# A change to a kernel

A Trainium2 kernel in raw Bass. Each change is traced through the code before it is run; then its result is given, and at the end why.

## The inputs

From the reference program:

~~~python
kernel_name = 'mk_recurrent_d1_jaxref_r8_aba9d5'
~~~

The reference program's inputs, by name, type and shape:

~~~text
L0_attn_x: float32 [4, 512, 128]
L0_attn_Wq: float32 [128, 128]
L0_attn_bq: float32 [128]
L0_attn_Wl: float32 [128, 32]
L0_attn_bl: float32 [32]
L0_attn_Wk: float32 [32, 128]
L0_attn_bk: float32 [128]
L0_attn_Wv: float32 [32, 128]
L0_attn_bv: float32 [128]
L0_attn_Wo: float32 [128, 128]
L0_attn_bo: float32 [128]
L0_ffn_Wqkv: float32 [6, 128, 3072]
L0_ffn_q_scale: float32 [6, 64]
L0_ffn_k_scale: float32 [6, 64]
L0_ffn_Wo: float32 [6, 1024, 128]
L0_ffn_ln_g: float32 [6, 128]
L0_ffn_ln_b: float32 [6, 128]
L0_ffn_W1: float32 [6, 128, 682]
L0_ffn_b1: float32 [6, 682]
L0_ffn_W2: float32 [6, 341, 128]
L0_ffn_b2: float32 [6, 128]
~~~

## The kernel

This version passes the check below. Parts that the changes do not touch are left out, as marked.

~~~python
import concourse.bass as bass
from concourse import mybir
from contextlib import ExitStack
import numpy as np
B, S, D = 4, 512, 128
T = B * S
NT = T // 128
H = 16
DH = D // H
LAT = D // 4
DEPTH = 6
HD = 64
INNER = H * HD
PAIRS = INNER // 128
W = 32
NW = S // W
HID = int(D * 4 * 2 / 3)
HT = HID // 128
TAIL = HID - HT * 128
HN = HT + 1
NU = B * HN
NPAR = 5 + 2 * HN
NEG = -1e30
def gated_stack_kernel(nc, x, wq0, wl0, wk0, wv0, vec0, wog0, qkv, wo, par, w1, w2,
                       rot, mask, const, out):
    f32, bf16 = mybir.dt.float32, mybir.dt.bfloat16
    ALU, ACT, AX = mybir.AluOpType, mybir.ActivationFunctionType, mybir.AxisListType
    ds = bass.ds
    ctx = ExitStack()
    with ctx:
        def sb(name, shape, dt=f32):
            return ctx.enter_context(nc.sbuf_tensor(name, shape, dt))
        def sem(name):
            return ctx.enter_context(nc.semaphore(name))
        xT = sb("xT", [128, T])
        xs = sb("xs", [128, B, S])
        rot_sb = sb("rot_sb", [128, 4, S])
# ... lines 38 to 48 left out
        par_all = sb("par_all", [128, DEPTH * NPAR])
        par_sb = sb("par_sb", [128, NPAR])
        w1_sb = sb("w1_sb", [128, 2 * HID])
        w2_sb = sb("w2_sb", [128, HN, 128])
        big = sb("big", [128, 18 * T])
        def region(n, k=1):
            return big[:, n * T:(n + k) * T]
        qE, kE, uq, uk, xsw, qr, kr, sqq, sqk, P0, P1, oT = (region(n) for n in range(12))
        V = [region(12).rearrange("p (w c) -> p w c", c=128), region(13).rearrange("p (w c) -> p w c", c=128)]
        xsw = xsw.rearrange("p (w c) -> p w c", c=128)
        P = (P0, P1)
        Pv = [t.rearrange("p (h w c) -> p h w c", h=2, c=64) for t in P]
        PD = region(14, 4).rearrange("p (h w s b l) -> p h w s b l", h=2, s=2, b=B, l=W)
        rq_row = sb("rq_row", [128, 2, NW + 1, W])
        mx_row = sb("mx_row", [128, 2, NW + 1, W])
        dn_row = sb("dn_row", [128, 2, NW + 1, W])
        ss_t = sb("ss_t", [128, NW, 32])
        rn = sb("rn", [128, 4, NW])
        SKEW = NW + 2
        red = sb("red", [128, 2, 2 * SKEW])
        rsum = sb("rsum", [128, 2, 2 * SKEW])
        rk8 = sb("rk8", [128, 2, NW])
        mx = sb("mx", [128, 2, NW])
        dn = sb("dn", [128, 2, NW])
        rd = sb("rd", [128, 2, NW])
        xc, xsq, xn = region(0), region(1), region(2)
        gel = region(4).rearrange("p (s t) -> p s t", s=4)
        hid = region(7, 2)[:, 0:2 * HN * 512].rearrange("p (a j t) -> p a j t", a=2, j=HN)
        rstd_sb = region(10)[:, 0:512]
        x_n = region(10).rearrange("p (n d) -> p n d", d=D)
        gate, fin = region(0), region(1)
        x_in = region(17).rearrange("p (n d) -> p n d", d=D)
        s_new = region(17)
        sT, x_tok = region(12), region(13).rearrange("p (n d) -> p n d", d=D)
        mask_f = region(11)[:, 0:1024]
        qst = [region(n, 2).bitcast(bf16).rearrange("p (h t) -> p h t", h=H) for n in (0, 4)]
        kst = [region(n, 2).bitcast(bf16).rearrange("p (h t) -> p h t", h=H) for n in (2, 6)]
        PT = [region(n, 2).rearrange("p (c k t) -> p c k t", c=4, k=2) for n in (8, 10, 12)]
        V32 = region(14).rearrange("p (k h c) -> p k h c", k=4, c=32)
        l0 = region(15)
        qf, kf, raw, rden = (l0[:, 512 * n:512 * n + 512] for n in range(4))
        onorm = region(16).rearrange("p (g t) -> p g t", g=4)
        pieces = rot_sb[:].rearrange("p a t -> p (a t)")[:, 0:1536].bitcast(bf16).rearrange("p (a c t) -> p a c t", a=2, c=3)
        latA = sb("latA", [64, 512])
# ... lines 93 to 98 left out
        rstd0, var0, var0t = sb("rstd0", [128, NT]), sb("var0", [128, NT]), sb("var0t", [128, NT])
        ssg, ssw = sb("ssg", [128, 4, NW]), sb("ssw", [128, 4 * NW])
        varw = sb("varw", [128, NT, 32])
        rawT, rq0 = varw, var0
# ... lines 103 to 108 left out
        s_dram = nc.dram_tensor("scored_out", [128, T], f32, kind="Internal").ap()
        scratch = nc.dram_tensor("piece_scratch", [2, 3, 128, 512], bf16, kind="Internal").ap()
        X = ctx.enter_context(nc.psum_tensor("X", [128, 2048], f32))
        Y = ctx.enter_context(nc.psum_tensor("Y", [128, 2048], f32))
        def pairs(t, h):
            a = t[:, h]
            return bass.AP(a.tensor, a.offset, [list(a.ap[0]), [W, NW], [1, 2 * W]])
        def bank(t, n, k=1):
            return t[:, 512 * n:512 * (n + k)]
        ld_x, ld_c, ld_w0 = [sem(f"ld_x{q}") for q in range(4)], sem("ld_c"), sem("ld_w0")
        init_v, init_p = sem("init_v"), sem("init_p")
        i_var, i_rstd, i_xn, i_tr, i_xT = (sem(n) for n in ("i_var", "i_rstd", "i_xn", "i_tr", "i_xT"))
        dv = sem("dv")
        a_q, a_lat, a_latA, a_k, a_vmm, a_pc, a_v, a_qf, a_kf = (
            sem(n) for n in ("a_q", "a_lat", "a_latA", "a_k", "a_vmm", "a_pc", "a_v", "a_qf", "a_kf"))
        a_scr, a_st, a_s, a_mx, a_mp, a_mt, a_mr, a_mrow = (
            sem(n) for n in ("a_scr", "a_st", "a_s", "a_mx", "a_mp", "a_mt", "a_mr", "a_mrow"))
        a_rT = sem("a_rT")
        a_sT, a_exp, a_pv, a_raw, a_den, a_rec, a_on, a_acc, a_out = (
            sem(n) for n in ("a_sT", "a_exp", "a_pv", "a_raw", "a_den", "a_rec", "a_on", "a_acc", "a_out"))
        ld_qkv, ld_wo, ld_rot, rot_ok = sem("ld_qkv"), sem("ld_wo"), sem("ld_rot"), sem("rot_ok")
        s_saved, ld_end, pd_zero, pd_ok, sq_ok, xs_zero = (sem(n) for n in ("s_saved", "ld_end", "pd_zero", "pd_ok", "sq_ok", "xs_zero"))
        xs_ok, xsw_ok, par_ok = sem("xs_ok"), sem("xsw_ok"), sem("par_ok")
        p_mm, p_ev = sem("p_mm"), sem("p_ev")
        v_mm, v_ev = sem("v_mm"), sem("v_ev")
        ss_mm, ss_tr, rn_ok, rq_ok, m_ok = (sem(n) for n in ("ss_mm", "ss_tr", "rn_ok", "rq_ok", "m_ok"))
        u_ok, c_ok, sh_ok, r_ok = (sem(n) for n in ("u_ok", "c_ok", "sh_ok", "r_ok"))
        s_mm, s_rd, s_sub, e_ok, d_ok, pn_ok = (sem(n) for n in ("s_mm", "s_rd", "s_sub", "e_ok", "d_ok", "pn_ok"))
        o_mm, o_ev, y_mm, y_add = (sem(n) for n in ("o_mm", "o_ev", "y_mm", "y_add"))
        ld_w = sem("ld_w")
        c_mm, c_ev, var_mm, var_ev, rs_ok, rb_mm, t_ok, xn_ok = (
            sem(n) for n in ("c_mm", "c_ev", "var_mm", "var_ev", "rs_ok", "rb_mm", "t_ok", "xn_ok"))
        h_mm, g_ok, h_ok, z_mm, z_add = (sem(n) for n in ("h_mm", "g_ok", "h_ok", "z_mm", "z_add"))
        f_g, f_p, f_tr, f_o, st = (sem(n) for n in ("f_g", "f_p", "f_tr", "f_o", "st"))
        rs, vr = sem("rs"), sem("vr")
        sm, lo, po = sem("sm"), sem("lo"), sem("po")
        passed = sem("passed")
        block = ctx.enter_context(nc.Block())
        BESIDE = 20
        AHEAD = 32 - BESIDE
        top_slots = (bank(X, 0, 2), bank(X, 2, 2), bank(Y, 0, 2))
        def stand(eng):
            eng.sem_inc(passed, 1)
        @block.sync
        def _(sp):
# ... lines 154 to 189 left out
            sp.wait_ge(a_out, B + 1)
            sp.dma_start(s_dram, s_new).then_inc(s_saved, 16)
            def next_qkv(it):
                sp.wait_ge(v_mm, 4 * it + 4)
                stand(sp)
                sp.dma_start(slab[:], qkv[it + 1]).then_inc(ld_qkv, 16)
            def next_wo(it):
                sp.wait_ge(y_mm, 4 * it + 4)
                stand(sp)
                sp.dma_start(wo_sb[:], wo[it + 1]).then_inc(ld_wo, 16)
            with sp.Fori(0, DEPTH - 1) as L:
# ... lines 201 to 205 left out
                sp.wait_ge(r_ok, 2 * PAIRS * L + 2 * PAIRS)
                stand(sp)
                sp.dma_start(rot_sb[:], rot.rearrange("p (a t) -> p a t", a=4)).then_inc(ld_rot, 16)
                next_wo(L * PAIRS + PAIRS - 2)
                next_wo(L * PAIRS + PAIRS - 1)
                sp.wait_ge(z_mm, 4 * L + 4)
                stand(sp)
                sp.dma_start(w1_sb[:], w1[L + 1]).then_inc(ld_w, 16)
                sp.dma_start(w2_sb[:, 0:HT, :],
# ... lines 215 to 223 left out
            sp.wait_ge(y_mm, 4 * DEPTH * PAIRS)
            sp.wait_ge(s_saved, 16)
            sp.dma_start(sT, s_dram).then_inc(ld_end, 16)
            sp.dma_start(x_tok, xv).then_inc(ld_end, 16)
            ov = out.rearrange("(n p) d -> p n d", p=128)
            for q in range(4):
# ... lines 230 to 233 left out
        def _(pe):
            def mm(o, l, r, start=True, stop=True, **k):
                return pe.matmul(o, l, r, start=start, stop=stop, **k)
            pe.wait_ge(ld_c, 48)
            pe.wait_ge(init_v, 7)
            for n in range(NT):
                pe.wait_ge(i_xn, n + 1)
                pe.transpose(Y[:, n * 128:n * 128 + 128], x_n[:, n, :], ident).then_inc(i_tr, 1)
            pe.wait_ge(ld_w0, 96)
            pe.wait_ge(i_xT, 4)
            pe.sem_inc(a_sT, 64)
            pe.sem_inc(s_mm, 2)
            pe.sem_inc(o_mm, 1)
            def l0_qk(b):
                xb = xT[:, ds(b * S, S)]
                mm(bank(Y, 0), wq0_sb[:], xb).then_inc(a_q, 1)
                mm(bank(Y, 1)[0:LAT], wl0_sb[:], xb).then_inc(a_lat, 1)
                pe.wait_ge(a_latA, b + 1)
                pe.wait_ge(a_qf, b + 1)
                mm(bank(Y, 0), wk0_sb[:], latA[0:LAT, :]).then_inc(a_k, 1)
            def l0_v(b):
                for k in range(4):
                    i = mm(bank(Y, 2)[:, 128 * k:128 * k + 128], latA[0:LAT + 1, 128 * k:128 * k + 128], wv0_sb[:])
                i.then_inc(a_vmm, 1)
            def l0_top(b, par, n):
                h, q = n // 4, n % 4
                if n == 0:
                    pe.wait_ge(a_kf, b + 1)
                    pe.wait_ge(a_st, 192 * b + 192)
                if n >= 2:
                    pe.wait_ge(a_mx, 64 * b + n - 1)
                mm(bank(Y, n % 2), qst[par][0:72, h, 128 * q:128 * q + 128], kst[par][0:72, h, :]).then_inc(a_s, 1)
            def l0_top2(b, par, m, first):
                if m == 0:
                    pe.wait_ge(a_kf, b + 1)
                    pe.wait_ge(a_st, 192 * b + 192)
                if m >= 3:
                    pe.wait_ge(a_mx, 64 * b + 2 * m - 4)
                for n in (2 * m, 2 * m + 1):
                    h, q = n // 4, n % 4
                    mm(top_slots[(m - first) % 3][:, 512 * (n % 2):512 * (n % 2) + 512],
                       qst[par][0:72, h, 128 * q:128 * q + 128], kst[par][0:72, h, :]).then_inc(a_s, 1)
            def l0_rows(b):
                pe.wait_ge(a_mp, b + 1)
                stand(pe)
                for q in range(4):
                    i = pe.transpose(bank(Y, 0).bitcast(bf16)[0:48, 128 * q:128 * q + 128],
                                     mpc[:, q].rearrange("p c h -> p (c h)"), identb[:])
                i.then_inc(a_mt, 1)
                pe.wait_ge(a_mr, b + 1)
# ... lines 284 to 297 left out
            def l0_unit(b, par, lot, c):
                if lot == 0 and c == 0:
                    pe.wait_ge(a_mrow, 48 * b + 48)
                h, n = 4 * (lot // 2) + c, 4 * lot + c
                if n >= 2:
                    pe.wait_ge(a_exp, 32 * b + n - 1)
                for k in range(2):
                    t = 2 * (lot % 2) + k
                    i = mm(bank(X, 2 * (n % 2) + k), kst[par][0:99, h, 128 * t:128 * t + 128], qst[par][0:99, h, :])
                i.then_inc(a_sT, 1)
                if c % 2 and lot:
                    l0_pv(b, lot - 1, c // 2)
            def l0_out(b, g):
                pe.wait_ge(a_on, 4 * b + g + 1)
                if g == 0:
                    pe.wait_ge(a_out, b + 1)
                i = mm(bank(Y, 3), wog_sb[:, g, :], onorm[:, g, :], start=g == 0, stop=g == 3)
                if g == 3:
                    i.then_inc(a_acc, 1)
# ... lines 317 to 346 left out
            YB = (1, 2, 3, 0)
            def project(it, t, ns=range(4)):
                if t == 0:
                    pe.wait_ge(ld_qkv, 16 * it + 16)
                for n in ns:
                    b = YB[n]
                    if t == 0:
                        pe.wait_ge(y_add, 4 * it + n + 1)
                    else:
                        pe.wait_ge(p_ev, 8 * it + n + 1)
                    mm(bank(Y, b), slab[:, t, :], xs[:, b, :]).then_inc(p_mm, 1)
            def project_v(it):
                for w in range(NW):
                    if w % 4 == 0:
                        pe.wait_ge(p_ev, 8 * it + 5 + (3, 0, 1, 2)[w // 4])
                    i = mm(Y[:, 128 * w:128 * w + 128], xsw[:, w, :], slab[:, 2, :])
                    if w % 4 == 3:
                        i.then_inc(v_mm, 1)
            def norms(it):
                pe.wait_ge(v_ev, 4 * it + 1)
                pe.wait_ge(sq_ok, 2 * it + 2)
                for t in range(2):
                    for b in range(B):
                        i = mm(bank(Y, 0)[32 * b:32 * b + 32], headsum[:, t, :], (sqq, sqk)[t][:, S * b:S * b + S],
                               start=t == 0, stop=t == 1)
                i.then_inc(ss_mm, 1)
            BESIDE_S = {(0, 7): (0, 3)}
            def scores(it, beside=False):
                pe.wait_ge(o_ev, 4 * it + 4)
                for n in range(4):
                    mm(bank(X, n), identb[:], mask_sb[:, 512 * (n % 2):512 * (n % 2) + 512])
                pe.wait_ge(r_ok, 2 * it + 2)
                stand(pe)
                for h in range(2):
                    for w in range(NW):
                        n = 2 * W if w < NW - 1 else W
                        for b in range(B):
                            i = mm(X[32 * b:32 * b + 32, 1024 * h + 64 * w:1024 * h + 64 * w + n],
                                   kr[64 * h:64 * h + 64, S * b + W * w:S * b + W * w + W],
                                   qr[64 * h:64 * h + 64, S * b + W * w:S * b + W * w + n],
                                   start=False, stop=True, skip_group_check=True)
                        if beside and (h, w) in BESIDE_S:
                            t, n = BESIDE_S[h, w]
                            project(it + 1, t, (n,))
                    i.then_inc(s_mm, 1)
            def outputs(it, par, step):
                pe.wait_ge(s_rd, 2 * step + 2)
                pe.wait_ge(v_ev, 4 * it + 4)
                pe.wait_ge(pd_ok, 4 * it + 4)
                for w in range(NW):
                    bank_end = w % 4 == 3
                    parts = ((0, 1), (1, 2)) if bank_end else ((0, 2),)
                    for a, e in parts if w < NW - 1 else ((0, 1),):
                        c = 128 * (w + a)
                        for h in range(2):
                            i = mm(X[64 * h:64 * h + 64, c:c + 128 * (e - a)], V[par][:, w, 64 * h:64 * h + 64],
                                   PD[:, h, w, a:e].rearrange("p s b l -> p (s b l)"),
                                   start=w == 0 or a == 1, stop=w % 4 == 3 and a == 0, skip_group_check=True)
                        if bank_end and a == 0:
                            i.then_inc(o_mm, 1)
            def out_project(it, next_in_banks):
                pe.wait_ge(ld_wo, 16 * it + 16)
                for n, b in enumerate(YB):
                    pe.wait_ge(o_ev, 4 * it + n + 9)
                    pe.wait_ge(y_add, 4 * it + n + 9)
                    if next_in_banks:
                        pe.wait_ge(v_ev, 4 * it + 9 + b)
                        if b == 0:
                            pe.wait_ge(ss_tr, it + 3)
                    mm(bank(Y, b), wo_sb[:], oT[:, S * n:S * n + S]).then_inc(y_mm, 1)
            with pe.Fori(0, DEPTH) as L:
                pe.wait_ge(xs_ok, 4 * L + 2)
# ... lines 419 to 423 left out
                def start(it):
                    pe.wait_ge(ss_tr, it + 1)
                    pe.wait_ge(v_ev, 4 * it + 4)
                def step(it, par):
                    pe.wait_ge(s_rd, 2 * it)
                    start(it)
                    project(it + 1, 0, range(3))
                    scores(it, True)
                    project(it + 1, 1, range(0, 4))
                    outputs(it - 1, 1 - par, it)
                    project_v(it + 1)
                    norms(it + 1)
                    out_project(it - 1, True)
                it = L * PAIRS
                start(it)
# ... lines 439 to 454 left out
                for b in range(B):
                    mm(bank(Y, b), centre, xs[:, b, :]).then_inc(c_mm, 1)
                pe.wait_ge(o_ev, 4 * PAIRS * L + 4 * PAIRS + 8)
                for b in range(B):
# ... lines 459 to 462 left out
                for b in range(B):
                    mm(bank(Y, b), pickrow[32 * b:32 * b + 32, :], rstd_sb[32 * b:32 * b + 32, :]).then_inc(rb_mm, 1)
                slots = (bank(X, 0, 2), bank(X, 2, 2), bank(Y, 0, 2))
                pe.wait_ge(ld_w, 48 * L + 48)
                pe.wait_ge(t_ok, 4 * L + 4)
                def down(b):
                    if b >= 2:
                        pe.wait_ge(z_add, 4 * L + b + 3)
                    for j in range(HN):
                        pe.wait_ge(h_ok, NU * L + HN * b + j + 1)
                        k = 128 if j < HT else TAIL
                        i = mm(bank(Y, 2 + b % 2), w2_sb[0:k, j, :], hid[0:k, b % 2, j, :], start=j == 0, stop=j == HT)
                    i.then_inc(z_mm, 1)
                for b in range(B):
                    pe.wait_ge(xn_ok, 4 * L + b + 1)
                    for j in range(HN):
# ... lines 479 to 483 left out
                        mm(s[0:m, 0:512], w1_sb[:, 128 * j:128 * j + m], xn[:, S * b:S * b + S])
                        mm(s[0:m, 512:1024], w1_sb[:, HID + 128 * j:HID + 128 * j + m], xn[:, S * b:S * b + S]).then_inc(h_mm, 1)
                        if j == 1 and b:
                            down(b - 1)
# ... lines 488 to 494 left out
        def _(act):
            def copy(o, i):
                return act.activation(o, i, ACT.Copy)
            act.sem_inc(o_ev, 8)
            act.sem_inc(a_out, 1)
            for q in range(4):
                act.wait_ge(i_tr, 4 * q + 4)
                copy(xT[:, S * q:S * q + S], bank(Y, q)).then_inc(i_xT, 1)
            act.wait_ge(ld_w0, 96)
            act.wait_ge(init_p, 9)
            def l0_latent(b):
                act.wait_ge(a_lat, b + 1)
                act.activation(latA[0:LAT, :], bank(Y, 1)[0:LAT], ACT.Identity,
                               bias=vec0_sb[0:LAT, 3:4]).then_inc(a_latA, 1)
            def l0_exps(b):
                for lot in range(8):
                    if lot >= 3:
                        act.wait_ge(a_pv, 8 * b + lot - 2)
                    for c in range(4):
                        n = 4 * lot + c
                        act.wait_ge(a_sT, 32 * b + n + 65)
                        act.activation(PT[lot % 3][:, c], bank(X, 2 * (n % 2), 2).rearrange("p (k t) -> p k t", k=2),
                                       ACT.Exp).then_inc(a_exp, 1)
                act.wait_ge(a_acc, b + 1)
                act.activation(s_new[:, ds(b * S, S)], bank(Y, 3), ACT.Identity, bias=vec0_sb[:, 2:3]).then_inc(a_out, 1)
# ... lines 520 to 524 left out
            def project(it, t, ns=range(4), first=False):
                if not first and ns[0] == 0:
                    act.wait_ge(u_ok, 2 * it + t - 1)
                    act.wait_ge(c_ok, 2 * it + t - 1)
                for n in ns:
                    b = (1, 2, 3, 0)[n]
                    act.wait_ge(p_mm, 8 * it + 4 * t + n + 1)
                    copy((qE, kE)[t][:, S * b:S * b + S], bank(Y, b)).then_inc(p_ev, 1)
            def squares(it):
                for t in range(2):
                    act.wait_ge(p_ev, 8 * it + 4 * t + 4)
                    act.activation((sqq, sqk)[t], (qE, kE)[t], ACT.Square).then_inc(sq_ok, 1)
            def diagonal(it, par, bs):
                act.wait_ge(pn_ok, 2 * it + 2)
                act.wait_ge(o_mm, 4 * it + 1)
                for b in bs:
                    r = slice(32 * b, 32 * b + 32)
                    copy(PD[r, :, :, :, b, :].rearrange("p h w s l -> p (h w s) l"),
                         P[par][r].rearrange("p (n l) -> p n l", l=W)).then_inc(pd_ok, 1)
            def project_v(it, par):
                for c in range(4):
                    act.wait_ge(v_mm, 4 * it + c + 1)
                    copy(V[par][:, 4 * c:4 * c + 4, :], bank(Y, c).rearrange("p (w c) -> p w c", c=128)).then_inc(v_ev, 1)
            def exps(it, par, h):
                act.wait_ge(s_sub, 2 * it + h + 1)
                Ph = P[par][:, 1024 * h:1024 * h + 1024]
                act.activation(Ph, Ph, ACT.Exp).then_inc(e_ok, 1)
            def outputs(it):
                for n in range(4):
                    act.wait_ge(o_mm, 4 * it + n + 2)
                    copy(oT[:, S * n:S * n + S], bank(X, n)).then_inc(o_ev, 1)
            def first_step(it):
                project(it + 1, 0)
                project(it + 1, 1)
                squares(it + 1)
                exps(it, 0, 0)
                project_v(it + 1, 1)
                exps(it, 0, 1)
                diagonal(it, 0, (0, 1))
            def step(it, par):
                project(it + 1, 0)
                diagonal(it - 1, 1 - par, (2, 3))
                project(it + 1, 1, (0,))
                exps(it, par, 0)
                project(it + 1, 1, (1, 2, 3))
                exps(it, par, 1)
                squares(it + 1)
                outputs(it - 1)
                project_v(it + 1, 1 - par)
                diagonal(it, par, (0, 1))
            with act.Fori(0, DEPTH) as L:
                act.wait_ge(z_add, 4 * L + 4)
                copy(xs[0:64, :, :], xT[0:64].rearrange("p (b t) -> p b t", b=B)).then_inc(xs_ok, 1)
                act.wait_ge(par_ok, L + 1)
                project(L * PAIRS, 0, first=True)
                project(L * PAIRS, 1, first=True)
                squares(L * PAIRS)
                project_v(L * PAIRS, 0)
                first_step(L * PAIRS)
                with act.Fori(0, PAIRS // 2 - 1) as j:
                    for k in range(2):
                        step(L * PAIRS + j * 2 + k + 1, 1 - k)
                it = L * PAIRS + PAIRS - 1
                diagonal(it - 1, 0, (2, 3))
                exps(it, 1, 0)
                exps(it, 1, 1)
                outputs(it - 1)
                diagonal(it, 1, (0, 1))
                outputs(it)
                act.wait_ge(y_add, 4 * PAIRS * L + 4 * PAIRS + 12)
                copy(xs[0:64, :, :], xT[0:64].rearrange("p (b t) -> p b t", b=B)).then_inc(xs_ok, 1)
                for b in range(B):
                    act.wait_ge(c_mm, 4 * L + b + 1)
                    act.activation(xsq[:, S * b:S * b + S], bank(Y, b), ACT.Square)
                    act.activation(xc[:, S * b:S * b + S], bank(Y, b), ACT.Identity,
                                   scale=par_sb[:, 2:3]).then_inc(c_ev, 1)
                for b in range(B):
                    act.wait_ge(t_ok, 4 * L + b + 1)
                    act.activation(xn[:, S * b:S * b + S], xn[:, S * b:S * b + S], ACT.Identity,
                                   bias=par_sb[:, 3:4]).then_inc(xn_ok, 1)
                slots = (bank(X, 0, 2), bank(X, 2, 2), bank(Y, 0, 2))
                for n in range(NU):
                    j = n % HN
                    act.wait_ge(h_mm, NU * L + n + 1)
                    if n >= 4:
                        act.wait_ge(h_ok, NU * L + n - 3)
                    m = 128 if j < HT else TAIL
                    act.activation(gel[0:m, n % 4, :], slots[n % 3][0:m, 512:1024], ACT.Gelu,
                                   bias=par_sb[0:m, 5 + HN + j:6 + HN + j]).then_inc(g_ok, 1)
            for b in range(B):
                if b == 0:
                    act.wait_ge(z_add, 4 * DEPTH + 4)
                act.activation(gate[:, S * b:S * b + S], xT[:, S * b:S * b + S], ACT.Silu).then_inc(f_g, 1)
        @block.vector
        def _(v):
            steps = [0]
            def link(ins, s, base):
                steps[0] += 1
                ins.then_inc(s, 1)
                v.wait_ge(s, base + steps[0])
            def bcast(a, n):
                return a.unsqueeze(2).broadcast_to([128, a.shape[1], n])
            def inverse_root(r, a, t, s, base):
                i32 = mybir.dt.int32
                link(v.tensor_scalar(r.bitcast(i32), a.bitcast(i32), -0.5, float(0x5F3759DF), ALU.mult, ALU.add), s, base)
                for _ in range(4):
                    link(v.tensor_tensor(t, r, r, ALU.mult), s, base)
                    link(v.scalar_tensor_tensor(t, t, -0.5, a, ALU.mult, ALU.mult), s, base)
                    link(v.scalar_tensor_tensor(r, t, 1.5, r, ALU.add, ALU.mult), s, base)
            v.sem_inc(y_add, 12)
            v.sem_inc(z_add, 4)
# ... lines 636 to 658 left out
            def split(t, src, base):
                for c in range(3):
                    link(v.tensor_copy(pieces[:, t, c, :], src), lo, base)
                    if c < 2:
                        link(v.tensor_tensor(src, src, pieces[:, t, c, :], ALU.subtract), lo, base)
            def l0_qk(b):
                steps[0], base = 0, 17 * b
                v.wait_ge(a_q, b + 1)
                link(v.tensor_scalar(qf, bank(Y, 0), vec0_sb[:, 0:1], float(DH) ** -0.5, ALU.add, ALU.mult), lo, base)
                v.sem_inc(a_qf, 1)
                split(0, qf, base)
                v.sem_inc(a_pc, 1)
                v.wait_ge(a_k, b + 1)
                link(v.tensor_scalar(kf, bank(Y, 0), vec0_sb[:, 1:2], None, ALU.add), lo, base)
                v.sem_inc(a_kf, 1)
                split(1, kf, base)
                v.sem_inc(a_pc, 1)
            def l0_v(b):
                v.wait_ge(a_vmm, b + 1)
                v.tensor_copy(V32[:, :, :, 0:DH], bank(Y, 2).rearrange("p (k h c) -> p k h c", k=4, c=DH)).then_inc(a_v, 1)
            def l0_top(b, ns):
                for n in ns:
                    v.wait_ge(a_s, 64 * b + n + 1)
                    v.tensor_reduce(mx0[:, n // 4, n % 4:n % 4 + 1], bank(Y, n % 2), AX.X, ALU.max).then_inc(a_mx, 1)
            def l0_top2(b, ms, first):
                for m in ms:
                    n = 2 * m
                    v.wait_ge(a_s, 64 * b + n + 2)
                    v.tensor_reduce(mx0[:, n // 4, n % 4:n % 4 + 2], top_slots[(m - first) % 3].rearrange("p (q t) -> p q t", q=2),
                                    AX.X, ALU.max).then_inc(a_mx, 2)
# ... lines 689 to 702 left out
            def l0_group(b, g):
                v.wait_ge(a_pv, 8 * b + 2 * g + 2)
                if g:
                    v.wait_ge(a_on, 4 * b + g)
                v.tensor_copy(raw, bank(Y, 2)).then_inc(a_raw, 1)
                v.wait_ge(a_raw, 4 * b + g + 1)
                v.transpose(rawT[:].rearrange("p w c -> p (w c)"), raw).then_inc(a_rT, 1)
                v.wait_ge(a_rT, 4 * b + g + 1)
                v.reciprocal(rq0[:], rawT[:, :, DH]).then_inc(a_den, 1)
                v.wait_ge(a_den, 4 * b + g + 1)
                v.transpose(rden.rearrange("p (w c) -> p w c", c=32), bcast(rq0[:], 32)).then_inc(a_rec, 1)
            def l0_step(b):
                l0_qk(b + 1)
                l0_group(b, 0)
                l0_group(b, 1)
                l0_top(b + 1, range(0, 28 - BESIDE))
                l0_group(b, 2)
                l0_top(b + 1, range(28 - BESIDE, AHEAD))
                l0_group(b, 3)
                l0_top2(b + 1, range(AHEAD // 2, 22), AHEAD // 2)
                l0_v(b + 1)
                l0_top2(b + 1, range(22, 32), AHEAD // 2)
                l0_rows(b + 1)
# ... lines 726 to 733 left out
            def softmax_top(it, par, h):
                Ph = P[par][:, 1024 * h:1024 * h + 1024]
                v.wait_ge(s_mm, 2 * it + h + 1 + 2)
                v.wait_ge(m_ok, 2 * it + h + 1)
                v.tensor_tensor(Ph, X[:, 1024 * h:1024 * h + 1024], Ph, ALU.mult).then_inc(s_rd, 1)
                v.wait_ge(s_rd, 2 * it + h + 1)
                base = 12 * it
                link(v.tensor_reduce(skew(red, h), Ph.rearrange("p (n c) -> p n c", c=32), AX.X, ALU.max,
                                     apply_transpose=True), sm, base)
                link(v.tensor_tensor(mx[:, h, :], red[:, h, 0:NW], red[:, h, NW + 1:2 * NW + 1], ALU.max), sm, base)
                link(v.transpose(mx_row[:, h, 0:NW, :], bcast(mx[:, h, :], 32)), sm, base)
                v.tensor_tensor(Pv[par][:, h], Pv[par][:, h], pairs(mx_row, h), ALU.subtract).then_inc(s_sub, 1)
            def softmax_sums(it, par, h):
                base = 12 * it
                v.wait_ge(e_ok, 2 * it + h + 1)
                link(v.tensor_reduce(skew(rsum, h), P[par][:, 1024 * h:1024 * h + 1024].rearrange("p (n c) -> p n c", c=32),
                                     AX.X, ALU.add, apply_transpose=True), sm, base)
                link(v.tensor_tensor(dn[:, h, :], rsum[:, h, 0:NW], rsum[:, h, NW + 1:2 * NW + 1], ALU.add), sm, base)
                link(v.reciprocal(rd[:, h, :], dn[:, h, :]), sm, base)
                v.transpose(dn_row[:, h, 0:NW, :], bcast(rd[:, h, :], 32)).then_inc(d_ok, 1)
            def skew(t, h):
                return t[:, h, :].rearrange("p (s k) -> p k s", s=2)[:, 0:NW, :]
            SWAP = [(i + 16) % 32 for i in range(32)]
            def cos_part(it, t):
                v.wait_ge(p_ev, 8 * it + 4 * t + 4)
                v.wait_ge(s_mm, 2 * it + 2)
                v.tensor_tensor((qr, kr)[t].rearrange("p (b t) -> p b t", b=B),
                                (qE, kE)[t].rearrange("p (b t) -> p b t", b=B),
                                rot_sb[:, 2 * t:2 * t + 1, :].broadcast_to([128, B, S]), ALU.mult).then_inc(c_ok, 1)
            def sin_part(it, t):
                v.wait_ge(u_ok, 2 * it + t + 1)
                stand(v)
                v.stream_shuffle((uq, uk)[t], (uq, uk)[t], SWAP).then_inc(sh_ok, 1)
            def norms_read(it):
                v.wait_ge(ss_mm, it + 1)
                v.transpose(ss_t[:].rearrange("p w c -> p (w c)"), bank(Y, 0)).then_inc(ss_tr, 1)
            def norms(it):
                v.wait_ge(ss_tr, it + 1)
                c, base, steps[0] = steps[0], 14 * it, 0
                link(v.tensor_scalar(ssg[:], ss_t[:, :, 0:4].rearrange("p w c -> p c w"), 1e-24, None, ALU.max), rs, base)
                flat = "p c w -> p (c w)"
                inverse_root(rn[:].rearrange(flat), ssg[:].rearrange(flat), ssw[:], rs, base)
                assert steps[0] == 14
                steps[0] = c
                for h in range(2):
                    v.transpose(rq_row[:, h, 0:NW, :], bcast(rn[:, h, :], 32)).then_inc(rq_ok, 1)
            xw = xT[:, :].rearrange("p (b w l) -> p w b l", b=B, l=W)
            def add_y(it):
                for n, b in enumerate((1, 2, 3, 0)):
                    v.wait_ge(y_mm, 4 * it + n + 1)
                    v.wait_ge(y_add, 4 * it + n + 9)
                    v.tensor_tensor(xw[:, 4 * n:4 * n + 4], bank(Y, b).rearrange("p (w b l) -> p w b l", w=4, b=B),
                                    xw[:, 4 * n:4 * n + 4], ALU.add).then_inc(y_add, 1)
            def first_step(it):
                steps[0] = 0
                softmax_top(it, 0, 0)
                cos_part(it + 1, 0)
                sin_part(it + 1, 0)
                cos_part(it + 1, 1)
                sin_part(it + 1, 1)
                norms_read(it + 1)
                norms(it + 1)
                softmax_top(it, 0, 1)
                softmax_sums(it, 0, 0)
                softmax_sums(it, 0, 1)
                assert steps[0] == 12
            def step(it, par):
                steps[0] = 0
                softmax_top(it, par, 0)
                softmax_top(it, par, 1)
                cos_part(it + 1, 0)
                softmax_sums(it, par, 0)
                sin_part(it + 1, 0)
                softmax_sums(it, par, 1)
                cos_part(it + 1, 1)
                sin_part(it + 1, 1)
                norms_read(it + 1)
                add_y(it - 1)
                norms(it + 1)
                assert steps[0] == 12
            v.wait_ge(ld_c, 48)
            v.wait_ge(xs_zero, 1)
            v.wait_ge(i_xT, 4)
            v.wait_ge(a_out, B + 1)
            x4 = xT[:, :].rearrange("p (b t) -> p b t", b=B)
            with v.Fori(0, DEPTH) as L:
                v.wait_ge(z_add, 4 * L + 4)
# ... lines 821 to 828 left out
                v.tensor_copy(xsw.rearrange("p w (b l) -> p w b l", b=B),
                              xs[:].rearrange("p b (w l) -> p w b l", w=NW)).then_inc(xsw_ok, 1)
                v.wait_ge(rot_ok, 2 * L + 2)
                cos_part(L * PAIRS, 0)
# ... lines 833 to 835 left out
                norms_read(L * PAIRS)
                norms(L * PAIRS)
                first_step(L * PAIRS)
                with v.Fori(0, PAIRS // 2 - 1) as j:
                    for k in range(2):
                        step(L * PAIRS + j * 2 + k + 1, 1 - k)
                steps[0] = 0
                it = L * PAIRS + PAIRS - 1
                softmax_top(it, 1, 0)
                softmax_top(it, 1, 1)
                softmax_sums(it, 1, 0)
                softmax_sums(it, 1, 1)
                v.wait_ge(pn_ok, 2 * it + 2)
                v.wait_ge(o_mm, 4 * it + 1)
                for b in (2, 3):
                    r = slice(32 * b, 32 * b + 32)
                    v.tensor_copy(PD[r, :, :, :, b, :].rearrange("p h w s l -> p (h w s) l"),
                                  P[1][r].rearrange("p (n l) -> p n l", l=W)).then_inc(pd_ok, 1)
                add_y(it - 1)
                add_y(it)
                v.wait_ge(y_add, 4 * PAIRS * L + 4 * PAIRS + 12)
                v.tensor_copy(xs[64:128, :, 1:S], x4[64:128, :, 0:S - 1]).then_inc(xs_ok, 1)
                v.wait_ge(var_mm, L + 1)
                steps[0] = 0
                base = 15 * L
                link(v.transpose(varw[:].rearrange("p w c -> p (w c)"), bank(X, 0)), vr, base)
                link(v.tensor_scalar(var0[:], varw[:, :, 0], 1e-5, None, ALU.add), vr, base)
                inverse_root(rstd0[:], var0[:], var0t[:], vr, base)
                v.transpose(rstd_sb.rearrange("p (w c) -> p w c", c=32), bcast(rstd0[:], 32)).then_inc(rs_ok, 1)
                assert steps[0] == 15
# ... lines 866 to 869 left out
                def add_z(b):
                    v.wait_ge(z_mm, 4 * L + b + 1)
                    v.scalar_tensor_tensor(xT[:, S * b:S * b + S], bank(Y, 2 + b % 2), par_sb[:, 4:5],
                                           xT[:, S * b:S * b + S], ALU.add, ALU.add).then_inc(z_add, 1)
                for b in range(B):
                    for j in range(HN):
                        n = HN * b + j
                        v.wait_ge(g_ok, NU * L + n + 1)
                        if j == 0 and b >= 2:
                            v.wait_ge(z_mm, 4 * L + b - 1)
                        m = 128 if j < HT else TAIL
                        v.scalar_tensor_tensor(hid[0:m, b % 2, j, :], slots[n % 3][0:m, 0:512], par_sb[0:m, 5 + j:6 + j],
                                               gel[0:m, n % 4, :], ALU.add, ALU.mult).then_inc(h_ok, 1)
                        if j == HN - 1 and b:
                            add_z(b - 1)
                add_z(B - 1)
            v.wait_ge(ld_end, 32)
            for b in range(B):
                v.wait_ge(f_g, b + 1)
                v.tensor_tensor(fin[:, S * b:S * b + S], sT[:, S * b:S * b + S], gate[:, S * b:S * b + S], ALU.mult).then_inc(f_p, 1)
            for q in range(4):
                v.wait_ge(f_tr, q + 1)
                v.tensor_tensor(x_tok[:, 4 * q:4 * q + 4, :], bank(X, q).rearrange("p (n d) -> p n d", d=D),
                                x_tok[:, 4 * q:4 * q + 4, :], ALU.add).then_inc(f_o, 1)
        @block.gpsimd
        def _(pool):
            n = 0
            def fill(a, value):
                nonlocal n
                pool.memset(a, value).then_inc(init_p, 1)
                n += 1
                pool.wait_ge(init_p, n)
            for p in range(2):
                fill(qst[p][64:96, :, :], 0.0)
                fill(kst[p][64:96, :, :], 0.0)
                fill(kst[p][96:99, :, :], 1.0)
                if p == 0:
                    fill(latA[32:64, :], 1.0)
                    fill(V32[:, :, :, DH:32], 1.0)
            fill(xs[64:128, :, 0:1], 0.0)
            pool.sem_inc(xs_zero, 1)
            pool.wait_ge(init_v, 7)
            with pool.Fori(0, B) as b:
                for g in range(4):
                    pool.wait_ge(a_rec, 4 * b + g + 1)
                    pool.tensor_tensor(onorm[:, g, :], raw, rden, ALU.mult).then_inc(a_on, 1)
            def sin_part(it, t):
                pool.wait_ge(p_ev, 8 * it + 4 * t + 4)
                pool.tensor_tensor((uq, uk)[t].rearrange("p (b t) -> p b t", b=B),
                                   (qE, kE)[t].rearrange("p (b t) -> p b t", b=B),
                                   rot_sb[:, 2 * t + 1:2 * t + 2, :].broadcast_to([128, B, S]), ALU.mult).then_inc(u_ok, 1)
            def join(it, t):
                pool.wait_ge(c_ok, 2 * it + t + 1)
                pool.wait_ge(sh_ok, 2 * it + t + 1)
                pool.tensor_tensor((qr, kr)[t], (qr, kr)[t], (uq, uk)[t], ALU.add).then_inc(r_ok, 1)
            def norms(it, par):
                pool.wait_ge(rs, 14 * it + 14)
                stand(pool)
                pool.tensor_scalar(rk8[:], rn[:, 2:4, :], 8.0, None, ALU.mult).then_inc(po, 1)
                pool.wait_ge(po, it + 1)
                for h in range(2):
                    pool.wait_ge(rq_ok, 2 * it + h + 1)
                    pool.tensor_tensor(Pv[par][:, h], rk8[:, h, :].unsqueeze(2).broadcast_to([128, NW, 64]),
                                       pairs(rq_row, h), ALU.mult).then_inc(m_ok, 1)
            def normalise(it, par, h):
                pool.wait_ge(d_ok, 2 * it + h + 1)
                pool.tensor_tensor(Pv[par][:, h], Pv[par][:, h], pairs(dn_row, h), ALU.mult).then_inc(pn_ok, 1)
            def first_step(it):
                sin_part(it + 1, 0)
                sin_part(it + 1, 1)
                join(it + 1, 0)
                join(it + 1, 1)
                norms(it + 1, 1)
                normalise(it, 0, 0)
                normalise(it, 0, 1)
            def step(it, par):
                sin_part(it + 1, 0)
                sin_part(it + 1, 1)
                normalise(it, par, 0)
                join(it + 1, 0)
                normalise(it, par, 1)
                join(it + 1, 1)
                pool.wait_ge(pd_ok, 4 * it)
                norms(it + 1, 1 - par)
            pool.wait_ge(a_out, B + 1)
            pool.wait_ge(s_saved, 16)
            pool.memset(region(14, 4), 0.0).then_inc(pd_zero, 1)
            pool.wait_ge(pd_zero, 1)
            with pool.Fori(0, DEPTH) as L:
                pool.wait_ge(rot_ok, 2 * L + 2)
                sin_part(L * PAIRS, 0)
                sin_part(L * PAIRS, 1)
                join(L * PAIRS, 0)
                join(L * PAIRS, 1)
                norms(L * PAIRS, 0)
                first_step(L * PAIRS)
                with pool.Fori(0, PAIRS // 2 - 1) as j:
                    for k in range(2):
                        step(L * PAIRS + j * 2 + k + 1, 1 - k)
                it = L * PAIRS + PAIRS - 1
                normalise(it, 1, 0)
                normalise(it, 1, 1)
def _constants():
    f = np.float32
    half = np.arange(0, HD, 2, dtype=f)
    inv = (1.0 / f(10000.0) ** (half / f(HD))).astype(f)
    t = np.arange(S, dtype=f)
# ... lines 977 to 983 left out
    idx, sign = np.tile(idx, 2), np.tile(sign, 2).astype(f)
# ... lines 985 to 992 left out
    m = np.tile(np.concatenate([own, nxt], axis=1), (1, NW))
    m[:, -W:] = NEG
    mask = np.tile(m, (4, 1)).astype(f)
# ... lines 996 to 1006 left out
def _layout(i):
# ... lines 1008 to 1021 left out
    par = np.zeros((DEPTH, 128, NPAR), f)
    par[:, :, 0] = np.tile(g["L0_ffn_q_scale"][:, order], (1, 2))
    par[:, :, 1] = np.tile(g["L0_ffn_k_scale"][:, order], (1, 2))
# ... lines 1025 to 1034 left out
        par=par.transpose(1, 0, 2).reshape(128, DEPTH * NPAR), w1=g["L0_ffn_W1"], w2=g["L0_ffn_W2"],
        rot=rot, mask=mask, const=const)
def kernel(**inputs):
    import concourse.bacc as bacc
    from concourse.bass_utils import run_bass_kernel_spmd
    nc = bacc.Bacc("TRN2", target_bir_lowering=False, num_devices=1)
    arrays = {k: np.ascontiguousarray(a) for k, a in _layout(inputs).items()}
    args = {k: nc.dram_tensor(k, a.shape, mybir.dt.from_np(a.dtype), kind="ExternalInput").ap() for k, a in arrays.items()}
    out = nc.dram_tensor("out", (T, D), mybir.dt.float32, kind="ExternalOutput").ap()
    gated_stack_kernel(nc, **args, out=out)
    r = run_bass_kernel_spmd(nc, [arrays], core_ids=[0])
    return r.results[0]["out"].reshape(B, S, D)
~~~

## The check

Each version is built for the chip and then run in the instruction-level simulator with its race detector on. The run must end, and the outputs must be finite and agree with the reference within bounds. A version can fail by a data race, a semaphore race, a deadlock, NaN or inf, wrong values, a read of memory that it has not written, or a refusal by the build. The simulator fills memory that was never written with NaN and refuses most reads of bytes that still belong to an earlier tile. The race detector takes semaphore waits and drains, with what follows from them, as order. Queue order serves between TensorE's matmuls and transposes, except in the row-tile case below; on another engine it does not order a compute instruction's write after an earlier compute instruction's read, whatever the distance. It also counts as data races, when nothing orders them, two engines on one PSUM bank and 32-partition quadrant, reads included; two matmuls from different row tiles of one tiling mode into one bank and quadrant; and two Pool instructions in which different Q7 cores both read or both write the same 16 partitions, the cores being counted from each operand's start partition. A wait on an engine's compute instruction covers its earlier compute instructions. Most reads of SBUF or PSUM bytes last written under another tensor's name are refused, padding included.

## Change 1, to the kernel above

~~~diff
--- before.py
+++ after.py
@@ -58,7 +58,6 @@
         xsw = xsw.rearrange("p (w c) -> p w c", c=128)
         P = (P0, P1)
         Pv = [t.rearrange("p (h w c) -> p h w c", h=2, c=64) for t in P]
-        PD = region(14, 4).rearrange("p (h w s b l) -> p h w s b l", h=2, s=2, b=B, l=W)
         rq_row = sb("rq_row", [128, 2, NW + 1, W])
         mx_row = sb("mx_row", [128, 2, NW + 1, W])
         dn_row = sb("dn_row", [128, 2, NW + 1, W])
@@ -127,7 +126,7 @@
         a_sT, a_exp, a_pv, a_raw, a_den, a_rec, a_on, a_acc, a_out = (
             sem(n) for n in ("a_sT", "a_exp", "a_pv", "a_raw", "a_den", "a_rec", "a_on", "a_acc", "a_out"))
         ld_qkv, ld_wo, ld_rot, rot_ok = sem("ld_qkv"), sem("ld_wo"), sem("ld_rot"), sem("rot_ok")
-        s_saved, ld_end, pd_zero, pd_ok, sq_ok, xs_zero = (sem(n) for n in ("s_saved", "ld_end", "pd_zero", "pd_ok", "sq_ok", "xs_zero"))
+        s_saved, ld_end, sq_ok, xs_zero = (sem(n) for n in ("s_saved", "ld_end", "sq_ok", "xs_zero"))
         xs_ok, xsw_ok, par_ok = sem("xs_ok"), sem("xsw_ok"), sem("par_ok")
         p_mm, p_ev = sem("p_mm"), sem("p_ev")
         v_mm, v_ev = sem("v_mm"), sem("v_ev")
@@ -243,7 +242,7 @@
             pe.wait_ge(i_xT, 4)
             pe.sem_inc(a_sT, 64)
             pe.sem_inc(s_mm, 2)
-            pe.sem_inc(o_mm, 1)
+            pe.sem_inc(o_mm, 8)
             def l0_qk(b):
                 xb = xT[:, ds(b * S, S)]
                 mm(bank(Y, 0), wq0_sb[:], xb).then_inc(a_q, 1)
@@ -392,17 +391,18 @@
             def outputs(it, par, step):
                 pe.wait_ge(s_rd, 2 * step + 2)
                 pe.wait_ge(v_ev, 4 * it + 4)
-                pe.wait_ge(pd_ok, 4 * it + 4)
+                pe.wait_ge(pn_ok, 2 * it + 4)
+                stand(pe)
                 for w in range(NW):
-                    bank_end = w % 4 == 3
-                    parts = ((0, 1), (1, 2)) if bank_end else ((0, 2),)
-                    for a, e in parts if w < NW - 1 else ((0, 1),):
-                        c = 128 * (w + a)
+                    n = 2 * W if w < NW - 1 else W
+                    for b in range(B):
+                        r = slice(32 * b, 32 * b + 32)
                         for h in range(2):
-                            i = mm(X[64 * h:64 * h + 64, c:c + 128 * (e - a)], V[par][:, w, 64 * h:64 * h + 64],
-                                   PD[:, h, w, a:e].rearrange("p s b l -> p (s b l)"),
-                                   start=w == 0 or a == 1, stop=w % 4 == 3 and a == 0, skip_group_check=True)
-                        if bank_end and a == 0:
+                            i = mm(X[64 * h:64 * h + 64, S * b + W * w:S * b + W * w + n],
+                                   V[par][r, w, 64 * h:64 * h + 64],
+                                   P[par][r, 1024 * h + 64 * w:1024 * h + 64 * w + n],
+                                   start=w == 0, stop=w == NW - 1, skip_group_check=True)
+                        if w == NW - 1:
                             i.then_inc(o_mm, 1)
             def out_project(it, next_in_banks):
                 pe.wait_ge(ld_wo, 16 * it + 16)
@@ -534,13 +534,6 @@
                 for t in range(2):
                     act.wait_ge(p_ev, 8 * it + 4 * t + 4)
                     act.activation((sqq, sqk)[t], (qE, kE)[t], ACT.Square).then_inc(sq_ok, 1)
-            def diagonal(it, par, bs):
-                act.wait_ge(pn_ok, 2 * it + 2)
-                act.wait_ge(o_mm, 4 * it + 1)
-                for b in bs:
-                    r = slice(32 * b, 32 * b + 32)
-                    copy(PD[r, :, :, :, b, :].rearrange("p h w s l -> p (h w s) l"),
-                         P[par][r].rearrange("p (n l) -> p n l", l=W)).then_inc(pd_ok, 1)
             def project_v(it, par):
                 for c in range(4):
                     act.wait_ge(v_mm, 4 * it + c + 1)
@@ -551,7 +544,7 @@
                 act.activation(Ph, Ph, ACT.Exp).then_inc(e_ok, 1)
             def outputs(it):
                 for n in range(4):
-                    act.wait_ge(o_mm, 4 * it + n + 2)
+                    act.wait_ge(o_mm, 4 * it + n + 9)
                     copy(oT[:, S * n:S * n + S], bank(X, n)).then_inc(o_ev, 1)
             def first_step(it):
                 project(it + 1, 0)
@@ -560,10 +553,8 @@
                 exps(it, 0, 0)
                 project_v(it + 1, 1)
                 exps(it, 0, 1)
-                diagonal(it, 0, (0, 1))
             def step(it, par):
                 project(it + 1, 0)
-                diagonal(it - 1, 1 - par, (2, 3))
                 project(it + 1, 1, (0,))
                 exps(it, par, 0)
                 project(it + 1, 1, (1, 2, 3))
@@ -571,7 +562,6 @@
                 squares(it + 1)
                 outputs(it - 1)
                 project_v(it + 1, 1 - par)
-                diagonal(it, par, (0, 1))
             with act.Fori(0, DEPTH) as L:
                 act.wait_ge(z_add, 4 * L + 4)
                 copy(xs[0:64, :, :], xT[0:64].rearrange("p (b t) -> p b t", b=B)).then_inc(xs_ok, 1)
@@ -585,11 +575,9 @@
                     for k in range(2):
                         step(L * PAIRS + j * 2 + k + 1, 1 - k)
                 it = L * PAIRS + PAIRS - 1
-                diagonal(it - 1, 0, (2, 3))
                 exps(it, 1, 0)
                 exps(it, 1, 1)
                 outputs(it - 1)
-                diagonal(it, 1, (0, 1))
                 outputs(it)
                 act.wait_ge(y_add, 4 * PAIRS * L + 4 * PAIRS + 12)
                 copy(xs[0:64, :, :], xT[0:64].rearrange("p (b t) -> p b t", b=B)).then_inc(xs_ok, 1)
@@ -750,6 +738,8 @@
                                      AX.X, ALU.add, apply_transpose=True), sm, base)
                 link(v.tensor_tensor(dn[:, h, :], rsum[:, h, 0:NW], rsum[:, h, NW + 1:2 * NW + 1], ALU.add), sm, base)
                 link(v.reciprocal(rd[:, h, :], dn[:, h, :]), sm, base)
+                v.wait_ge(pn_ok, 2 * it + h + 1)
+                stand(v)
                 v.transpose(dn_row[:, h, 0:NW, :], bcast(rd[:, h, :], 32)).then_inc(d_ok, 1)
             def skew(t, h):
                 return t[:, h, :].rearrange("p (s k) -> p k s", s=2)[:, 0:NW, :]
@@ -777,13 +767,11 @@
                 steps[0] = c
                 for h in range(2):
                     v.transpose(rq_row[:, h, 0:NW, :], bcast(rn[:, h, :], 32)).then_inc(rq_ok, 1)
-            xw = xT[:, :].rearrange("p (b w l) -> p w b l", b=B, l=W)
             def add_y(it):
                 for n, b in enumerate((1, 2, 3, 0)):
                     v.wait_ge(y_mm, 4 * it + n + 1)
                     v.wait_ge(y_add, 4 * it + n + 9)
-                    v.tensor_tensor(xw[:, 4 * n:4 * n + 4], bank(Y, b).rearrange("p (w b l) -> p w b l", w=4, b=B),
-                                    xw[:, 4 * n:4 * n + 4], ALU.add).then_inc(y_add, 1)
+                    v.tensor_tensor(xT[:, S * n:S * n + S], bank(Y, b), xT[:, S * n:S * n + S], ALU.add).then_inc(y_add, 1)
             def first_step(it):
                 steps[0] = 0
                 softmax_top(it, 0, 0)
@@ -845,12 +833,6 @@
                 softmax_top(it, 1, 1)
                 softmax_sums(it, 1, 0)
                 softmax_sums(it, 1, 1)
-                v.wait_ge(pn_ok, 2 * it + 2)
-                v.wait_ge(o_mm, 4 * it + 1)
-                for b in (2, 3):
-                    r = slice(32 * b, 32 * b + 32)
-                    v.tensor_copy(PD[r, :, :, :, b, :].rearrange("p h w s l -> p (h w s) l"),
-                                  P[1][r].rearrange("p (n l) -> p n l", l=W)).then_inc(pd_ok, 1)
                 add_y(it - 1)
                 add_y(it)
                 v.wait_ge(y_add, 4 * PAIRS * L + 4 * PAIRS + 12)
@@ -908,6 +890,7 @@
                     fill(V32[:, :, :, DH:32], 1.0)
             fill(xs[64:128, :, 0:1], 0.0)
             pool.sem_inc(xs_zero, 1)
+            pool.sem_inc(pn_ok, 2)
             pool.wait_ge(init_v, 7)
             with pool.Fori(0, B) as b:
                 for g in range(4):
@@ -949,18 +932,16 @@
                 join(it + 1, 0)
                 normalise(it, par, 1)
                 join(it + 1, 1)
-                pool.wait_ge(pd_ok, 4 * it)
+                pool.wait_ge(o_mm, 4 * it + 8)
                 norms(it + 1, 1 - par)
             pool.wait_ge(a_out, B + 1)
-            pool.wait_ge(s_saved, 16)
-            pool.memset(region(14, 4), 0.0).then_inc(pd_zero, 1)
-            pool.wait_ge(pd_zero, 1)
             with pool.Fori(0, DEPTH) as L:
                 pool.wait_ge(rot_ok, 2 * L + 2)
                 sin_part(L * PAIRS, 0)
                 sin_part(L * PAIRS, 1)
                 join(L * PAIRS, 0)
                 join(L * PAIRS, 1)
+                pool.wait_ge(o_mm, 4 * PAIRS * L + 8)
                 norms(L * PAIRS, 0)
                 first_step(L * PAIRS)
                 with pool.Fori(0, PAIRS // 2 - 1) as j:
~~~

### Trace

**Step 1, hunks in order.**
- `PD` (view of `big`, regions 14 to 17) goes; `pd_zero` and `pd_ok` go.
- The PE pre-increment of `o_mm` goes from 1 to 8.
- PE `outputs`: waits `pn_ok` instead of `pd_ok`. It now issues 4 batches × 2 heads per window, K=32, from `V[par][r]` and `P[par][r]`, into `X[64h:64h+64, S*b+...]`, with four `o_mm` increments.
- ACT: `diagonal` and its calls go; `outputs` waits `4 * it + n + 9`.
- Vector: `softmax_sums` gains a `pn_ok` wait; `add_y` uses plain `xT` columns; the tail copies into `PD` go with their `pn_ok` and `o_mm` waits.
- Pool: `sem_inc(pn_ok, 2)`; `o_mm` waits replace `pd_ok`; the `s_saved` wait and the memset go.

**Step 2, legality and tile of the new matmul.** Both operands start at partition 32b with 32 rows; the output starts at partition 64h with 64 rows. The Trainium skill's TensorE page allows 0/32/64/96 as tile positions matching operand starts. Both operands are fp32. The widest output is 64 columns: w=14 writes 448..512 of bank b, w=15 writes 480..512. No bank is crossed.

**Step 3, do row tiles meet in one bank?** `S*b` is 512b, so row tile b writes only bank b of X, and the heads take different quadrants. The next `outputs` gives the same tile the same bank. Scores use another mode (64 rows by 32 columns) and are separated by `o_ev` and `s_rd` waits. No conflict.

**Step 4, written bits.** The PSUM page says that `first_mm` clears the bank × written quadrants. `start=w == 0` occurs once per (b, h): bank b, two quadrants, disjoint between heads. Then w=1 writes columns 32..96: 32..64 are set and add, 64..96 are clear and overwrite. A middle trip, w=7, writes 224..288: the first half adds, the second overwrites. Window 15 adds on 480..512. Every column is written.

**Step 5, values.** `project_v` uses `xsw[:, w, :]` in (b l) order as stationary, so V row 32b+l is key l of batch b in window w. P row 32b+l, columns 64w.., holds the queries of windows w and w+1. The product gives head outputs by time for batch b. `oT[:, S*n...]` therefore becomes batch-major, `out_project` takes the same slice, and `add_y` adds to `xT[:, S*n:S*n+S]`, whose layout is `(b t)`. The layouts agree.

**Step 6, `o_mm` counts.** At w=15 each b increments once after h=1. ACT for it=0 waits 9, 10, 11, 12, which is 8 plus b+1; for it=47 it waits 197..200, with a total of 8+192=200. Bank n is read only after its own two heads' last matmul, while PE goes on in other banks. Pool in step it waits 4it+8, meaning `outputs(it-1)` has finished. That is the reader of `P[1-par]`, which `norms(it+1, 1-par)` overwrites. At a layer start, `4 * PAIRS * L + 8` is 8 for L=0, met by the pre-increment, and 168 for L=5, all of `outputs(39)` included. `first_step` writes P1 under that same wait.

**Step 7, `pn_ok` counts.** Everything comes from Pool: 2 first, then two per iteration. PE waits 2it+4: both `normalise(it)` calls are done. Vector waits 2it+h+1: for it=0 that is 1 and 2, met by the `sem_inc`; for it=1, h=0 it is 3, the first `normalise(0)`. That is exactly the last reader of `dn_row[:, h]`. No other engine increments it.

**Step 8, does the new Pool wait form a cycle?** In step it, Pool waits for PE `outputs(it-1)`. PE needs `s_rd` 2it+2 from `softmax_top(it)`, which needs `m_ok` of `norms(it)`, issued in Pool's previous step; `r_ok` 2it+2 likewise. ACT's `project(it+1, 1)` needs PE's projection, which precedes `outputs`. Vector's new wait needs `normalise(it-1)`, before `norms(it)` in Pool order. Nothing waits ahead.

**Step 9, did `pd_ok` order X at the layer's end?** The old `diagonal(it, 1, (0, 1))` followed ACT's `outputs(it-1)`, so waiting for it also covered those X reads. Now `outputs(it)` with it=8L+7 could overwrite X before ACT has copied it. `out_project(it-1)` waits `o_ev` up to 4(it-1)+12=4it+8, all four copies, if it stands between. That PE call order lies in left-out lines. The printed ACT code settles it: `outputs(it)` writes `oT` after `o_mm` alone, so in the passing version `out_project(it-1)`, which reads the earlier `oT`, must already precede `outputs(it)`. Closed on that evidence.

**Step 10, removed Vector waits.** `rstd_sb` lies in region 10, which is P1, now read by PE. Before that write, `add_y(it)` waits `y_mm` of the last `out_project`, itself behind `outputs(it)` by its `o_ev` waits. P1's reads and Pool's normalising are therefore complete.

**Step 11, other reuse once covered by `diagonal`.** V: ACT finishes `outputs(it-1)`, waiting 4it+8, before `project_v(it+1, 1-par)`. `oT` rewriting: the `o_mm` wait follows the older `out_project` on PE. `rk8` in `first_step`: Vector's `u_ok` wait in `sin_part` covers Pool's earlier `norms`, and `sh_ok` brings that back to Pool. `rd`: intervening `link` waits cover its transpose.

**Step 12, the `s_saved` removal.** The save DMA reads region 17. Only the memset reused it; nothing printed writes regions 14 to 17 afterwards. The reload into `sT` still waits `s_saved`. No read remains of the bytes the memset filled.

**Step 13, weighing.** Nothing found fails. The riskiest new access is PE reading `P[par]` directly: producers close through `pn_ok` 2it+4, and reuse through Pool's `o_mm` 4it+8. The remaining doubt is the left-out PE tail of step 9. The forecast is a pass.

Verdict before the run: it passes the check (chance of passing: 87 in 100).

### Result

The version passed the check. It also gave the right result on a Trainium2 chip.

## Why change 1 passed

A near version failed with a data race:

~~~text
RaceCondition: Single-core race (core 0)
WRITE(dn_row) without proper synchronization with prior op READ(dn_row) which is Pool instruction #49, but this WRITE is only synchronized with Pool instructions through #48.
Prior Instruction I-5762 :  PL TensorTensor wait:S[d_ok]>=R[Pool_tmp_5696] out=[dt.float32@big_set+18432:[[36864, 128], [1, 1024]]] in=[dt.float32@big_set+18432:[[36864, 128], [1, 1024]], dt.float32@dn_row_set:[[1088, 128], [32, 16], [1, 64]]] op=AluOpType.mult  update:S[pn_ok]++1
Current Instruction I-5013 : DVE StreamTranspose wait:S[sm]>=R[DVE_tmp_5010] out=[dt.float32@dn_row_set:[[1088, 128], [1, 512]]] in=[dt.float32@rd_set:[[32, 128], [1, 16], [0, 32]]]  update:S[d_ok]++1
~~~

From that version to this one:

~~~diff
--- before.py
+++ after.py
@@ -392,5 +392,5 @@
                 pe.wait_ge(s_rd, 2 * step + 2)
                 pe.wait_ge(v_ev, 4 * it + 4)
-                pe.wait_ge(pn_ok, 2 * it + 2)
+                pe.wait_ge(pn_ok, 2 * it + 4)
                 stand(pe)
                 for w in range(NW):
@@ -739,4 +739,6 @@
                 link(v.tensor_tensor(dn[:, h, :], rsum[:, h, 0:NW], rsum[:, h, NW + 1:2 * NW + 1], ALU.add), sm, base)
                 link(v.reciprocal(rd[:, h, :], dn[:, h, :]), sm, base)
+                v.wait_ge(pn_ok, 2 * it + h + 1)
+                stand(v)
                 v.transpose(dn_row[:, h, 0:NW, :], bcast(rd[:, h, :], 32)).then_inc(d_ok, 1)
             def skew(t, h):
@@ -889,4 +891,5 @@
             fill(xs[64:128, :, 0:1], 0.0)
             pool.sem_inc(xs_zero, 1)
+            pool.sem_inc(pn_ok, 2)
             pool.wait_ge(init_v, 7)
             with pool.Fori(0, B) as b:
~~~

The place that could most easily break is `dn_row`. Vector's `softmax_sums` rewrites it and Pool's `normalise` reads it.

In the starting kernel, ACT's `diagonal(it, 0, (0, 1))` waited on `pn_ok` before the next `exps`. Vector therefore learned through `e_ok` that `normalise` had finished. The change removes `diagonal`.

From the second `step` of a layer, Pool's `join` follows the earlier `normalise` calls, so `r_ok` and `s_mm` carry the order. In `first_step`, both `join` calls and `norms` come before `normalise(it, 0, 0)`, so neither `r_ok` nor `m_ok` covers it.

The near version shows this gap. Its message names Pool #49 reading `dn_row`, with the `big` operand at 18432 = 9 × 2048 (P0, head 0), against a Vector transpose synchronized only through #48. Likely #49 is `normalise(it, 0, 0)` of `first_step`, #48 the last `norms` product, and the writer is in the first `step`.

Here `v.wait_ge(pn_ok, 2 * it + h + 1)` stands before the transpose. With `pool.sem_inc(pn_ok, 2)`, it=0 passes at 1 and 2. At it=1, h=0 the value 3 means that `normalise(0, 0, 0)` is done. PE's wait moves by the same two, to `2 * it + 4`.

The rule, from the check and the message, is that a write must be ordered by waits after another engine's earlier read.

The trace in hindsight. The forecast was right. Step 7 decided it. It counted `pn_ok` correctly and named the value 3 as the last reader of `dn_row`, the pair in the near version's message, though it did not say that `diagonal` had carried this order before.

Step 12 is false in "Only the memset reused it": the removed `PD` copies also wrote region 17, since `PD` covered regions 14 to 17. Those writes go too, so its conclusion stands.

Step 8 is false for the first `step` of a layer in "before `norms(it)` in Pool order": `first_step` issues `norms(it + 1, 1)` before its `normalise` calls. Those calls still stand ahead of Pool's `o_mm` wait in that `step` and need only the earlier `d_ok`, so no cycle forms.

Step 9 rested on left-out PE lines and inferred the order from the passing code. The pass settles that doubt for the race detector.

The other counts hold: `o_mm` ends at 8 + 4 × 48 = 200, and Pool's wait at L=5 is 168.

To carry over. When a copy on a third engine is removed, list the waits it carried and check each shared row buffer's last reader against its next write, especially in a first step whose order of calls differs from the steady step. Where a semaphore gets a starting value, recount every wait on it.
